# A change to a kernel

A Trainium2 kernel in raw Bass. Each change is traced through the code before it is run; then its result is given, and at the end why.

## The inputs

From the reference program:

~~~python
kernel_name = 'mk_prb_d1_jaxref_r8_34d001'
_drawn_inputs = setup_inputs
def setup_inputs(seed: int=0):
    np.random.seed(seed)
    _w = jnp.asarray
    def _L0_attn_setup():
        import jax, jax.numpy as jnp
        import numpy as np
        B, T, D = (1, 256, 512)
        H, G = (32, 8)
        HD = D // H
        REP = H // G
        KV_DIM = 2 * HD * G
        key = jax.random.key(seed)
        k0, k1, k2, k3 = jax.random.split(key, 4)
        x = jax.random.normal(k0, (B, T, D), dtype=jnp.float32)
        Wq = jax.random.normal(k1, (D, D), dtype=jnp.float32) * 0.02
        Wkv = jax.random.normal(k2, (D, KV_DIM), dtype=jnp.float32) * 0.02
        Wo = jax.random.normal(k3, (D, D), dtype=jnp.float32) * 0.02
        bo = jnp.zeros((D,), dtype=jnp.float32)
        return {'x': x, 'Wq': Wq, 'Wkv': Wkv, 'Wo': Wo, 'bo': bo}
    _L0_attn_in = _L0_attn_setup()
    def _L0_ffn_setup():
        import jax, jax.numpy as jnp
        import numpy as np
        H = 512
        I = 256
        E = 16
        TOPK = 4
        SI = 256
        key = jax.random.key(seed)
        ks = jax.random.split(key, 9)
        s = 0.02
        return {'hidden_states': jax.random.normal(ks[0], (2, 256, H), dtype=jnp.float32), 'gate_w': jax.random.normal(ks[1], (E, H), dtype=jnp.float32) * s, 'bias': jnp.zeros((E,), dtype=jnp.float32), 'Wg': jax.random.normal(ks[2], (E, I, H), dtype=jnp.float32) * s, 'Wu': jax.random.normal(ks[3], (E, I, H), dtype=jnp.float32) * s, 'Wd': jax.random.normal(ks[4], (E, H, I), dtype=jnp.float32) * s, 'Sg': jax.random.normal(ks[5], (SI, H), dtype=jnp.float32) * s, 'Su': jax.random.normal(ks[6], (SI, H), dtype=jnp.float32) * s, 'Sd': jax.random.normal(ks[7], (H, SI), dtype=jnp.float32) * s}
    _L0_ffn_in = _L0_ffn_setup()
    _d = {'L0_attn_x': _L0_attn_in['x'], 'L0_attn_Wq': _L0_attn_in['Wq'], 'L0_attn_Wkv': _L0_attn_in['Wkv'], 'L0_attn_Wo': _L0_attn_in['Wo'], 'L0_attn_bo': _L0_attn_in['bo'], 'L0_ffn_gate_w': _L0_ffn_in['gate_w'], 'L0_ffn_bias': _L0_ffn_in['bias'], 'L0_ffn_Wg': _L0_ffn_in['Wg'], 'L0_ffn_Wu': _L0_ffn_in['Wu'], 'L0_ffn_Wd': _L0_ffn_in['Wd'], 'L0_ffn_Sg': _L0_ffn_in['Sg'], 'L0_ffn_Su': _L0_ffn_in['Su'], 'L0_ffn_Sd': _L0_ffn_in['Sd']}
    _x0 = _d['L0_attn_x']
    _d['L0_attn_x'] = jax.random.normal(jax.random.fold_in(jax.random.key(seed), 1), (4, 256, 512), dtype=_x0.dtype)
    del _x0
    return _d
def setup_inputs(seed=0):
    import zlib
    import numpy as np
    out = dict(_drawn_inputs(seed))
    spreads = {'L0_attn_bo': (0.0, 0.1), 'L0_ffn_bias': (0.0, 0.53)}
    factors = {'L0_attn_Wq': 8.0,
     'L0_ffn_gate_w': 4.329,
     'L0_ffn_Wg': 3.313,
     'L0_ffn_Wu': 3.262,
     'L0_ffn_Wd': 3.241}
    for name, (base, spread) in spreads.items():
        noise = np.random.default_rng([zlib.crc32(name.encode()), seed]).standard_normal(out[name].shape)
        drawn = base * np.exp(spread * noise) if base else spread * noise
        out[name] = jnp.asarray(drawn.astype(out[name].dtype))
    for name, factor in factors.items():
        out[name] = (out[name] * factor).astype(out[name].dtype)
    return out
~~~

## The kernel

This version passes the check below. Parts that the changes do not touch are left out, as marked.

~~~python
from contextlib import ExitStack
import concourse.bass as bass
from concourse import mybir
F32 = mybir.dt.float32
F32R = mybir.dt.float32r
BF16 = mybir.dt.bfloat16
F16 = mybir.dt.float16
I32 = mybir.dt.int32
ALU = mybir.AluOpType
ACT = mybir.ActivationFunctionType
AX = mybir.AxisListType
P = 128
B, T, D = 4, 256, 512
NTOK = B * T
NT = NTOK // P
KD = D // P
H, G = 32, 8
HD = D // H
REP = H // G
QT = T // P
NE, TOPK, FI = 16, 4, 256
FK = FI // P
NSLOT = (TOPK * NTOK + (NE - TOPK) + NE * (P - 1)) // P
BESIDE = ((0, 1), (2,), (3,), (4, 5), (6,), (7, 8), (9,), (10, 11))
SPS = sum(len(s) for s in BESIDE)
assert B * SPS == NSLOT + 1 and SPS % 2 == 0
NCOL = 1 + NSLOT
WCOLS = KD * 2 * FI + FK * D
GUC = KD * 2 * FI
PARTS = (slice(0, GUC), slice(GUC, WCOLS))
HALVES = (slice(0, GUC // 2), slice(GUC // 2, GUC))
STEPS = HALVES + PARTS[1:]
VG = G * HD + NE
TERMS = ((0, 0), (1, 0), (2, 0), (0, 1), (1, 1), (0, 2))
QROWS = len(TERMS) * HD
MROWS = 2
VCOL = 3 * HD + 1
QF = H * HD // P
UNITS = 2 + 2 * B
EARLY = 4
MAXIMA_AT = {2: 0, 3: 1, 4: 2, 5: 3}
SHARED = 1
SCALE = HD ** -0.5
BIG = 1.0e30
EPS = 1e-5
class Steps:
    def __init__(self, eng, sem):
        self.eng, self.sem, self.n = eng, sem, 0
    def did(self, instruction):
        instruction.then_inc(self.sem, 1)
        self.n += 1
    def wait(self):
        self.eng.wait_ge(self.sem, self.n)
def block_program(nc, x, wqk, wvg, wo, bo, ebias, wexp, out):
    xn_rows = nc.dram_tensor("xn_rows", [NTOK + P, D], F32, kind="Internal").ap()
    q_parts = nc.dram_tensor("q_parts", [B, HD, 3, H, T], BF16, kind="Internal").ap()
    k_parts = nc.dram_tensor("k_parts", [HD, 3, G, NTOK], BF16, kind="Internal").ap()
    ctx = ExitStack()
    with ctx:
        def sb(name, shape, dt):
            return ctx.enter_context(nc.sbuf_tensor(name, shape, dt))
        def sem(name):
            return ctx.enter_context(nc.semaphore(name))
# ... lines 64 to 67 left out
        wqk_sb = sb("wqk_sb", [P, KD, (H + G) * HD], F32)
# ... lines 69 to 87 left out
        xgT = sb("xgT", [P, 2, 2, KD, P], F32R)
        th = sb("th", [P, 2, FI], F32)
        zh = sb("zh", [P, FI], F32)
        zz = sb("zz", [P, 2, FI], F32)
        zT = sb("zT", [P, 2, 2, FK, P], F32R)
# ... lines 93 to 105 left out
        negmT = sb("negmT", [MROWS * QT * H // 2, P], BF16)
# ... lines 107 to 123 left out
        where = sb("where", [P, 3, NCOL], I32)
# ... lines 125 to 144 left out
        q_packs = (q_pack[:, :, :], xT[:, :, :].rearrange("p k n -> p (k n)").bitcast(BF16).rearrange("p (h t) -> p h t", h=H))
        k_packs = (k_pack[:, :, :], wqk_sb[:, :, :].rearrange("p k n -> p (k n)")[:, 0:G * T // 2].bitcast(BF16)
                   .rearrange("p (g t) -> p g t", g=G))
        val = vg_sb[:, :, 0:G * HD].rearrange("p t (g d) -> p t g d", g=G)
        val_part = [v_pack[:, :, :, c * HD:(c + 1) * HD] for c in range(3)]
        psum = ctx.enter_context(nc.psum_tensor("psum", [P, 8, 512], F32))
        def bank(i, cols=512):
            return psum[:, i, 0:cols]
        def sems(names):
# ... lines 154 to 164 left out
        w_ready, w_high, w_low = (w_ready_high_low[i:i + 2] for i in (0, 2, 4))
# ... lines 166 to 175 left out
        y_out = [sem(f"y_out{i}") for i in range(2)]
        xn_stored = [sem(f"xn_stored{i}") for i in range(2)]
        parts_out = [sem(f"parts_out{i}") for i in range(2)]
        packed = [sem(f"packed{i}") for i in range(2)]
        packed_next, ones_next = sem("packed_next"), sem("ones_next")
        def arrivals(e):
            return e // 2 + 1 + e % 2
        PACK = 6 * 16
# ... lines 184 to 186 left out
            return 32 + 32 * (u // 2)
        def unit_bank(u):
            return min(u, 3) if u != EARLY else 0
        U1 = NT + 1
        GU, XT, DN, PV = 5, 6, 7, 4
        ZB, NM = 3, PV
        WO = (PV, 3)
        TRB = (0, 1, GU, XT)
        block = ctx.enter_context(nc.Block())
        def pack_half(eng, half, b):
            heads = slice(H // 2 * half, H // 2 * (half + 1))
            groups = slice(G // 2 * half, G // 2 * (half + 1))
            for part, (first, terms) in enumerate(((0, 3), (3, 2), (5, 1))):
                rows = slice(HD * first, HD * (first + terms))
                eng.dma_start(q_pack[rows, heads, :].rearrange("r h t -> r (h t)"),
                              q_parts[b, :, 0:terms, heads, :].rearrange("r c h t -> r c (h t)")).then_inc(packed[half], 16)
                eng.dma_start(k_pack[rows, groups, :].rearrange("r c t -> r (c t)"),
                              k_parts[:, part, 2 * b + half, :].rearrange("r (a n) -> r a n", a=1)
                              .broadcast_to([HD, terms, NTOK])).then_inc(packed[half], 16)
        def pack_one(eng, i, b):
            part, first, terms = ((0, 0, 3), (1, 3, 2), (2, 5, 1))[i // 2]
            rows = slice(HD * first, HD * (first + terms))
            if i % 2 == 0:
                eng.dma_start(q_packs[b % 2][rows].rearrange("r h t -> r (h t)"),
                              q_parts[b, :, 0:terms, :, :].rearrange("r c h t -> r c (h t)")).then_inc(packed_next, 16)
            else:
                eng.dma_start(k_packs[b % 2][rows].rearrange("r c t -> r (c t)"),
                              k_parts[:, part, 2 * b:2 * b + 2, :].rearrange("r (c a) n -> r c (a n)", c=1)
                              .broadcast_to([HD, terms, 2 * NTOK])).then_inc(packed_next, 16)
# ... lines 216 to 294 left out
        def _(pool):
# ... lines 296 to 367 left out
            def rows_of(s):
                return bass.IndirectOffsetOnAxis(ap=tab[:, s + 1, 0:1].bitcast(I32), axis=0)
# ... lines 370 to 378 left out
                for block_ in (first, second):
                    nc.gpsimd.affine_select(out=block_, in_=block_, compare_op=ALU.is_ge, fill=0.0, base=0,
                                            pattern=[[0, REP], [1, P]], channel_multiplier=-1).then_inc(masked, 1)
            def add_rows(b, j):
                s, par = SPS * b + (j - 1), 1 - j % 2
                pool.wait_ge(y_sb, s + 3)
                pool.wait_ge(y_out[1 - par], 8 * SPS * b + 16 * ((j + 1) // 2 + 1))
                if j == 0:
                    pool.wait_ge(att_out, 16 * b + 16)
                nc.gpsimd.indirect_dma_start(out=out, out_offset=rows_of(s), in_=ysb[:, par, :], in_offset=None,
                                             compute_op=ALU.add).then_inc(y_out[par], 16)
            def down_low(place, number):
                pool.wait_ge(w_high[1], number)
                nc.gpsimd.tensor_tensor(wsplit[:, place, 1, PARTS[1]], wraw[:, place, PARTS[1]],
                                        wsplit[:, place, 0, PARTS[1]].bitcast(F32), ALU.subtract).then_inc(w_low[1], 1)
            def first_in(s):
                return pool.value_load(where[0:1, 2, s + 1:s + 2], min_val=0, max_val=NE)
            def down_low_of(number):
                with pool.If(number > 0):
                    down_low(bass.ds((number + 1) % 2, 1), number)
                pool.end_ifs()
            def add_attention(b):
                pool.wait_ge(att_sb, QT * b + (QT + 1))
                pool.wait_ge(y_out[0], 8 * SPS * b + (8 * SPS + 16))
                pool.dma_start(out[T * b:T * (b + 1), :].rearrange("(t p) d -> p t d", p=P), att[:, :, :],
                               accum_op=ALU.add).then_inc(att_out, 16)
            def sequence(b, last):
                for g in range(G):
                    causal(b, g)
                    for j in BESIDE[g]:
                        if not (last and j + 3 >= SPS - 1):
                            gather(SPS * b + (j + 3), 1 - j % 2, SPS * b + (j + 2))
                        s = SPS * b + j
                        if 0 < s < NSLOT:
                            down_low_of(first_in(s))
                        add_rows(b, j)
                add_attention(b)
            pool.wait_ge(proj_ps, UNITS)
            pool.wait_ge(lo_done, UNITS)
            nc.gpsimd.memset(k_packs[1][QROWS:P], 1.0).then_inc(ones_next, 1)
            gather(0, 0, None)
            gather(1, 1, None)
            gather(2, 0, 1)
            pool.wait_ge(ones_next, 1)
            down_low(0, 1)
            pool.wait_ge(att_out, 16)
            for each in stored:
                pool.wait_ge(each, 8 * NT)
# ... lines 427 to 430 left out
        def _(act):
            S = nc.scalar.activation
# ... lines 433 to 460 left out
            def high_part(u):
                act.wait_ge(proj_ps, u + 1)
                if u >= 2:
                    act.wait_ge(parts_out[u % 2], units_out(u - 2))
                S(parts[:, 0, unit_parts(u), :], bank(unit_bank(u)).rearrange("p (f t) -> p f t", f=2),
                  ACT.Copy).then_inc(hi_done, 1)
            def middle_part(u):
                act.wait_ge(rem_done, u + 1)
                S(parts[:, 1, unit_parts(u), :], rest[u % 2].rearrange("p (f t) -> p f t", f=2),
                  ACT.Copy).then_inc(mid_done, 1)
            ws_high_part(2)
            for u in range(EARLY):
                high_part(u)
                middle_part(u)
            def tanh(n, par):
                act.wait_ge(gu_ps, n + 1 - (n >= U1) if isinstance(n, int) else n)
                if not isinstance(n, int) or n >= 2:
                    act.wait_ge(z_done, n - 1)
                S(th[:, par, :], bank(GU, FI), ACT.Tanh, scale=0.5).then_inc(th_done, 1)
            def z_high(n, par, source=ZB):
                act.wait_ge(zt_ps, n + 1)
                S(zT[:, par, 0, :, :], bank(source, FI).rearrange("p (k n) -> p k n", k=FK),
                  ACT.Copy).then_inc(zt_high, 1)
            def x_high(s, par):
                act.wait_ge(xt_ps, s + 1)
                S(xgT[:, par, 0, :, :], bank(XT).rearrange("p (k n) -> p k n", k=KD), ACT.Copy).then_inc(xt_high, 1)
            def weights_high(place, number, cols, part):
                act.wait_ge(w_ready[part], number)
                S(wsplit[:, place, 0, cols], wraw[:, place, cols], ACT.Copy).then_inc(w_high[part], 1)
            def first_in(s):
                return act.value_load(where[0:1, 2, s + 1:s + 2], min_val=0, max_val=NE)
            def gate_up_high(number):
                with act.If(number > 0):
                    place = bass.ds((number + 1) % 2, 1)
                    weights_high(place, number, HALVES[0], 0)
                    weights_high(place, number, HALVES[1], 0)
                act.end_ifs()
            def down_high(number):
                with act.If(number > 0):
                    weights_high(bass.ds((number + 1) % 2, 1), number, PARTS[1], 1)
                act.end_ifs()
            def y_evac(b, j):
                s, par = SPS * b + (j - 1), 1 - j % 2
                act.wait_ge(dn_ps, s + (U1 + 1))
                act.wait_ge(y_out[par], 8 * SPS * b + 16 * (j // 2 + 1))
                S(ysb[:, par, :], bank(DN), ACT.Copy, scale=tab[:, s + 1, 1:2]).then_inc(y_sb, 1)
            def minus_maxima(idx, half):
                act.wait_ge(nmT_ps, idx + 1)
                S(negmT[:, :], psum[0:MROWS * QT * H // 2, NM if idx else 2, 0:P], ACT.Copy).then_inc(nmT_sb, 1)
                act.wait_ge(nmT_sb, idx + 1)
                act.dma_start(q_packs[idx // 2 % 2][QROWS:QROWS + MROWS, H // 2 * half:H // 2 * (half + 1), :]
                              .rearrange("p h (q c) -> p (h q) c", q=QT),
                              negmT[:, :]).then_inc(nm_in, 16)
            def value_part(c):
                if c:
                    act.wait_ge(v_rest, c)
                S(val_part[c], val, ACT.Copy).then_inc(v_high if c < 2 else v_ready, 1)
            for n in range(NT):
                if n:
# ... lines 520 to 543 left out
            def numerators(b, g):
                act.wait_ge(st_ps, G * b + g + 1)
                act.wait_ge(lo16_done, G * b + g + 1)
                S(pexp[:, g % 2, :], psum[:, 0:3, :].rearrange("p a n -> p (a n)"), ACT.Exp,
                  scale=SCALE).then_inc(exp_done, 1)
            def high16(b, g):
                act.wait_ge(masked, 2 * (G * b + g + 1))
                act.wait_ge(pv_ps, G * b + g + 1)
                S(phi[:, g % 2, :], pexp[:, g % 2, :], ACT.Copy).then_inc(hi16_done, 1)
            def context_evac(b):
                for qt in range(QT):
                    act.wait_ge(ct_ps, QT * b + qt + 1)
                    S(ctxT[:, qt, :, :], bank(qt).rearrange("p (k n) -> p k n", k=KD), ACT.Copy).then_inc(ct_sb, 1)
            def sequence(b, last, ahead):
                for g in range(G):
                    numerators(b, g)
                    for j in BESIDE[g]:
                        s, par = SPS * b + j, j % 2
                        here, number = ahead
                        z_high(s + (U1 - 1), 1 - par)
                        if s + 1 < NSLOT:
                            x_high(s + 1, 1 - par)
                            gate_up_high(number)
                        if j == BESIDE[g][-1] and (g == 3 or g == 7 and not last):
                            minus_maxima(2 * b + (g // 4 + 1), 1 - g // 4)
                        if s < NSLOT:
                            tanh(s + U1, par)
                        ahead = number, first_in(s + 2) if s + 2 < NSLOT else None
                        if j == BESIDE[g][0]:
                            high16(b, g)
                        if 0 < s < NSLOT:
                            down_high(here)
                        y_evac(b, j)
                        if 0 < b < B - 1 and j < 6:
                            pack_one(act, j, b + 1)
                context_evac(b)
                return ahead
            ahead = None, first_in(1)
            for b in range(B):
                ahead = sequence(b, b == B - 1, ahead)
        @block.vector
        def _(dve):
            own = Steps(dve, dve_step)
            V = nc.vector
# ... lines 588 to 612 left out
            def xs_low_part(n):
                dve.wait_ge(xs_high, n + 1)
                V.tensor_tensor(xgT[:, n % 2, 1, :, :], xT[:, :, n * P:(n + 1) * P],
                                xgT[:, n % 2, 0, :, :].bitcast(F32), ALU.subtract).then_inc(xs_low, 1)
            def ws_low_part(i):
                dve.wait_ge(ws_high, i + 1)
                V.tensor_tensor(wsplit[:, SHARED, 1, STEPS[i]], wraw[:, 1, STEPS[i]], wsplit[:, SHARED, 0, STEPS[i]].bitcast(F32),
                                ALU.subtract).then_inc(ws_low, 1)
            def remainder(u):
# ... lines 622 to 624 left out
                V.tensor_tensor(rest[u % 2].rearrange("p (f t) -> p f t", f=2),
                                bank(unit_bank(u)).rearrange("p (f t) -> p f t", f=2),
                                parts[:, 0, unit_parts(u), :], ALU.subtract).then_inc(rem_done, 1)
            V.memset(negm[:, :, :, :, :], 0.0).then_inc(ones_set, 1)
            xs_low_part(0)
            xs_low_part(1)
            ws_low_part(0)
            def gated(n, par):
                dve.wait_ge(th_done, n + 1 - (n >= U1) if isinstance(n, int) else n)
                if not isinstance(n, int) or n:
                    dve.wait_ge(z_done, n)
                own.did(V.scalar_tensor_tensor(out=zh[:, :], in0=th[:, par, :], scalar=1.0, in1=bank(GU, FI),
                                               op0=ALU.add, op1=ALU.mult))
                own.wait()
                if not isinstance(n, int) or n >= 2:
                    dve.wait_ge(zt_ps, n - 1)
                V.scalar_tensor_tensor(out=zz[:, par, :], in0=zh[:, :], scalar=0.5, in1=psum[:, GU, FI:2 * FI],
                                       op0=ALU.mult, op1=ALU.mult).then_inc(z_done, 1)
            def over_experts(a):
                return a.rearrange("p (t a) -> p t a", a=1).broadcast_to([P, NT, NE])
# ... lines 645 to 734 left out
            def slot_experts():
# ... lines 736 to 744 left out
                op(V.tensor_tensor(sexp_i[:, 1, 1:NCOL], sexp_i[:, 0, 1:NCOL], sexp_i[:, 0, 0:NCOL - 1], ALU.subtract))
                V.tensor_tensor(where[:, 2, :], where[:, 1, :], sexp_i[:, 1, :], ALU.mult).then_inc(slots_known, 1)
            def shared_out(n):
                dve.wait_ge(dn_ps, n + 1)
                dve.wait_ge(base_in[n % 2], 16 * (n // 2 + 1))
                if n >= 2:
                    dve.wait_ge(stored[n % 2], 16 * (n // 2))
                V.tensor_tensor(ysb[:, n % 2, :], base[:, n % 2, :], bank(DN), ALU.add).then_inc(shared_done, 1)
            def z_low(n, par, source=ZB):
                dve.wait_ge(zt_high, n + 1)
                V.tensor_tensor(zT[:, par, 1, :, :], bank(source, FI).rearrange("p (k n) -> p k n", k=FK),
                                zT[:, par, 0, :, :].bitcast(F32), ALU.subtract).then_inc(zt_sb, 1)
            def maxima(m, g):
                for qt in range(QT):
                    dve.wait_ge(max_ps, QT * m + qt + 1)
                    s_ = (psum[:, 1:3, :] if qt else psum[:, 0:1, :]).rearrange("p a (r n) -> p (a r) n", n=(qt + 1) * P)
                    V.tensor_reduce(negm[:, g // 4, 0, REP * (g % 4):REP * (g % 4) + REP, qt], s_, AX.X, ALU.max,
                                    negate=True).then_inc(negm_done, 1)
                if g % 4 == 3:
                    dve.wait_ge(negm_done, QT * (m + 1))
                    whole, remainder = (negm[:, g // 4, c].rearrange("p h q -> p (h q)") for c in range(MROWS))
                    op(V.tensor_copy(negm_b[:, :], whole))
                    V.tensor_tensor(remainder, whole, negm_b[:, :], ALU.subtract).then_inc(negm_split, 1)
            def x_low(s, par):
                dve.wait_ge(xt_high, s + 1)
                V.tensor_tensor(xgT[:, par, 1, :, :], bank(XT).rearrange("p (k n) -> p k n", k=KD),
                                xgT[:, par, 0, :, :].bitcast(F32), ALU.subtract).then_inc(xt_sb, 1)
# ... lines 772 to 797 left out
            z_low(NT - 1, 1, ZB)
            x_low(0, 0)
            shared_out(NT - 1)
            dve.wait_ge(zt_ps, NT)
            dve.wait_ge(z_done, NT)
            V.memset(zz[:, 1, :], 0.0).then_inc(z_done, 1)
            def first_in(s):
                return dve.value_load(where[0:1, 2, s + 1:s + 2], min_val=0, max_val=NE)
            def gate_up_low(number):
                with dve.If(number > 0):
                    gu_low(bass.ds((number + 1) % 2, 1), number, 0)
                    gu_low(bass.ds((number + 1) % 2, 1), number, 1)
                dve.end_ifs()
            def low16(b, g):
                dve.wait_ge(hi16_done, G * b + g + 1)
                V.tensor_tensor(plo[:, g % 2, :], pexp[:, g % 2, :], phi[:, g % 2, :], ALU.subtract).then_inc(lo16_done, 1)
            def context(b, g):
                i = G * b + g
                dve.wait_ge(pv_ps, i + 3)
                sums = bank(PV, QT * REP * VCOL).rearrange("p (c n) -> p c n", c=QT * REP)
                own.did(V.reciprocal(den[:, :], sums[:, :, VCOL - 1]))
                V.tensor_reduce(csum[:, :, :], sums[:, :, 0:3 * HD].rearrange("p c (j d) -> p c d j", j=3), AX.X,
                                ALU.add).then_inc(csum_done, 1)
                own.wait()
                dve.wait_ge(csum_done, i + 2)
                V.tensor_tensor(ctxs[:, :, g * REP * HD:(g + 1) * REP * HD].rearrange("p a (r d) -> p a r d", r=REP),
                                csum[:, :, :].rearrange("p (a r) d -> p a r d", a=QT),
                                den[:, :].rearrange("p (a r c) -> p a r c", a=QT, c=1).broadcast_to([P, QT, REP, HD]),
                                ALU.mult).then_inc(ctx_done, 1)
                dve.wait_ge(ctx_done, i + 1)
            def attention_out(b):
                for qt in range(QT):
                    dve.wait_ge(wo_ps, QT * b + qt + 1)
                    if qt == 0:
                        dve.wait_ge(att_out, 16 * b + 16)
                    V.tensor_tensor(att[:, qt, :], bank(WO[qt]), bo_sb[:, :], ALU.add).then_inc(att_sb, 1)
            def sequence(b, last, number):
                for g in range(G):
                    for j in BESIDE[g]:
                        s = SPS * b + j
                        z_low(s + (U1 - 1), 1 - j % 2)
                        if s + 1 < NSLOT:
                            x_low(s + 1, 1 - j % 2)
                            gate_up_low(number)
                        if s < NSLOT:
                            gated(s + U1, j % 2)
                        number = first_in(s + 2) if s + 2 < NSLOT else None
                        if j == BESIDE[g][0] and not (last and g >= 4):
                            maxima(G * b + (g + 4), (g + 4) % G)
                        if j == BESIDE[g][0]:
                            if g:
                                context(b, g - 1)
                            low16(b, g)
                    if g == G - 1:
                        context(b, g)
                attention_out(b)
                return number
            dve.wait_ge(slots_known, 1)
            number = first_in(1)
            for b in range(B):
                number = sequence(b, b == B - 1, number)
        @block.tensor
        def _(pe):
            MM, TR = nc.tensor.matmul, nc.tensor.transpose
# ... lines 862 to 913 left out
            def split_weights(place, part, c):
                if isinstance(place, int):
                    return wsplit[:, place, part, c:c + 512]
                return wsplit[:, bass.ds(place, 1), part, c:c + 512].rearrange("p a n -> p (a n)")
            def split_product(dst, lhs, place, first_col, tiles):
                products = [(k, a, w) for k in range(tiles) for a, w in ((0, 0), (0, 1), (1, 0))]
                for m, (k, a, w) in enumerate(products):
                    c = first_col + k * 512
                    last = MM(dst, lhs(a, k), split_weights(place, w, c),
                              start=m == 0, stop=m == len(products) - 1)
                return last
            def gate_up(par, place):
                split_product(bank(GU), lambda a, k: xgT[:, par, a, k, :], place, 0, KD).then_inc(gu_ps, 1)
            def z_transpose(n, par, to=ZB):
                pe.wait_ge(z_done, n + 1)
                for k in range(FK):
                    last = TR(psum[:, to, k * P:(k + 1) * P], zz[:, par, k * P:(k + 1) * P], ident[:, :])
                last.then_inc(zt_ps, 1)
            def down(n, par, place):
                pe.wait_ge(zt_sb, n + 1)
                split_product(bank(DN), lambda a, k: zT[:, par, a, k, :], place, GUC, FK).then_inc(dn_ps, 1)
            def scores_for_max(b, m, g):
                for qt in range(QT):
# ... lines 937 to 947 left out
            def maxima_transpose(steps, half, to=NM):
                pe.wait_ge(negm_split, steps // 4)
                TR(psum[0:MROWS * QT * H // 2, to, 0:P], negm[:, half].rearrange("p c h q -> p (c h q)"),
                   ident[:, :]).then_inc(nmT_ps, 1)
            def rows_transpose(s, par, count):
                pe.wait_ge(xg_in[par], count)
                if not isinstance(s, int) or s:
                    pe.wait_ge(xt_sb, s)
                for k in range(KD):
                    last = TR(psum[:, XT, k * P:(k + 1) * P], xg[:, par, k * P:(k + 1) * P], ident[:, :])
                last.then_inc(xt_ps, 1)
            pe.wait_ge(ws_low, 2)
            for n in range(NT):
# ... lines 961 to 989 left out
                                      start=False, stop=m == NT * TOPK - 1, skip_group_check=True)
                    last.then_inc(table_ps, 1)
                if n == 6:
                    maxima_transpose(4, 0, 2)
                if n:
                    pe.wait_ge(ws_low, 3)
                    if n >= 2:
                        pe.wait_ge(shared_done, n - 1)
                    down(n - 1, (n - 1) % 2, SHARED)
            rows_transpose(0, 0, 16)
            pe.wait_ge(rem_done, UNITS)
            z_transpose(NT - 1, 1, ZB)
            pe.wait_ge(shared_done, NT - 1)
            down(NT - 1, 1, SHARED)
            def scores(b, g, max_steps):
                h0 = REP * g
                pe.wait_ge(exp_done, G * b + g + 1)
                pe.wait_ge(negm_done, 2 * max_steps)
                if g % 4 == 0:
                    pe.wait_ge(nm_in, 16 * (2 * b + g // 4 + 1))
                if g == 0:
                    pe.wait_ge(att_sb, QT * b + 1)
                rows = slice(0, QROWS + MROWS)
                for pr in range(2):
                    MM(psum[:, pr, :], k_packs[b % 2][rows, g, 0:P], q_packs[b % 2][rows, h0 + 2 * pr:h0 + 2 * pr + 2, :],
                       start=True, stop=True)
                MM(psum[:, 2, :], k_packs[b % 2][rows, g, P:T], q_packs[b % 2][rows, h0:h0 + REP, P:T],
                   start=True, stop=True).then_inc(st_ps, 1)
            def weighted(b, g):
                i = G * b + g
                pe.wait_ge(lo16_done, i + 3)
                pe.wait_ge(csum_done, i + 1)
                for qt in range(QT):
                    for r in range(REP):
                        c = (qt * REP + r) * VCOL
                        parts = [(p_, kt) for kt in range(qt + 1) for p_ in (phi, plo)]
                        for m, (p_, kt) in enumerate(parts):
                            col = r * T + qt * P if kt == 0 else 2 * 512 + r * P
                            last = MM(psum[:, PV, c:c + VCOL], p_[:, g % 2, col:col + P],
                                      v_pack[:, QT * (g % B) + kt, 2 * b + g // B, 0:VCOL],
                                      start=m == 0, stop=m == len(parts) - 1, skip_group_check=True)
                last.then_inc(pv_ps, 1)
            def output_projection(b, nm_count):
                pe.wait_ge(ctx_done, G * (b + 1))
                pe.wait_ge(exp_done, G * (b + 1) + 1)
                for qt in range(QT):
                    for k in range(KD):
                        last = TR(psum[:, qt, k * P:(k + 1) * P], ctxs[:, qt, k * P:(k + 1) * P], ident[:, :])
                    last.then_inc(ct_ps, 1)
                pe.wait_ge(nmT_sb, nm_count)
                if b == 0:
                    pe.wait_ge(wo_in, 16)
                for qt in range(QT):
                    pe.wait_ge(ct_sb, QT * b + qt + 1)
                    for k in range(KD):
                        last = MM(bank(WO[qt]), ctxT[:, qt, k, :], wo_sb[:, k, :], start=k == 0, stop=k == KD - 1)
                    last.then_inc(wo_ps, 1)
            pe.wait_ge(slots_known, 1)
            pe.wait_ge(v_ready, 1)
            pe.wait_ge(shared_done, NT)
            def sequence(b, last, before):
                s0 = SPS * b
                def expert_of(s):
                    number = pe.value_load(where[0:1, 1, s + 1:s + 2], min_val=1, max_val=NE)
                    return (number + 1) % 2, number
                prev = expert_of(s0 - 1) if b == 0 else before
                ahead = expert_of(s0)
                for g in range(G):
                    scores(b, g, G * b + (min(g + 4, G) if last else g + 4))
                    for j in BESIDE[g]:
                        s, first = s0 + j, j == BESIDE[g][0]
                        real = not (last and j == SPS - 1)
                        place, number = ahead
                        z_transpose(s + (U1 - 1), 1 - j % 2)
                        if not (last and j + 1 >= SPS - 1):
                            rows_transpose(s + 1, 1 - j % 2, 8 * SPS * b + 16 * ((j + 1) // 2 + 1))
                        if j == BESIDE[g][-1] and (g == 3 or g == 7 and not last):
                            pe.wait_ge(csum_done, G * b + g + 1)
                            maxima_transpose(G * b + (g + 5), 1 - g // 4)
                        if real:
                            pe.wait_ge(w_low[0], 2 * number)
                            pe.wait_ge(xt_sb, s + 1)
                            gate_up(j % 2, place)
                            if j < SPS - (2 if last else 1):
                                ahead = expert_of(s + 1)
                        if first and not (last and g >= 4):
                            pe.wait_ge(exp_done, G * b + g + 2)
                            if b == 0 and g == 0:
                                pe.wait_ge(packed[1], PACK)
                            if g == 4:
                                pe.wait_ge(packed_next, PACK * (b + 1))
                            if b == 0 and g == 4:
                                pe.wait_ge(ones_next, 1)
                            scores_for_max(b, G * b + (g + 4), (g + 4) % G)
                        pe.wait_ge(w_low[1], prev[1])
                        pe.wait_ge(y_sb, s + 1)
                        down(s + (U1 - 1), 1 - j % 2, prev[0])
                        if first:
                            if g:
                                weighted(b, g - 1)
                        elif g == G - 1:
                            if not last:
                                pe.wait_ge(nmT_sb, 2 * b + 3)
                            weighted(b, g)
                        if real:
                            prev = place, number
                output_projection(b, 2 * b + (2 if last else 3))
                return prev
            before = None
            for b in range(B):
                before = sequence(b, b == B - 1, before)
def kernel(**inputs):
    import concourse.bacc as bacc
    import numpy as np
# ... lines 1104 to 1111 left out
    down = np.concatenate([a["L0_ffn_Wd"], a["L0_ffn_Sd"][None]])
# ... lines 1113 to 1126 left out
    args = [nc.dram_tensor(name, v.shape, mybir.dt.from_np(v.dtype), kind="ExternalInput").ap() for name, v in laid.items()]
    out = nc.dram_tensor("out", (NTOK + P, D), F32, kind="ExternalOutput").ap()
# ... lines 1129 to 1132 left out
~~~

## The check

Each version is built for the chip and then run in the instruction-level simulator with its race detector on. The run must end, and the outputs must be finite and agree with the reference within bounds. A version can fail by a data race, a semaphore race, a deadlock, NaN or inf, wrong values, a read of memory that it has not written, or a refusal by the build. The simulator fills memory that was never written with NaN and refuses most reads of bytes that still belong to an earlier tile. The race detector takes semaphore waits and drains, with what follows from them, as order. Queue order serves between TensorE's matmuls and transposes, except in the row-tile case below; on another engine it does not order a compute instruction's write after an earlier compute instruction's read, whatever the distance. It also counts as data races, when nothing orders them, two engines on one PSUM bank and 32-partition quadrant, reads included; two matmuls from different row tiles of one tiling mode into one bank and quadrant; and two Pool instructions in which different Q7 cores both read or both write the same 16 partitions, the cores being counted from each operand's start partition. A wait on an engine's compute instruction covers its earlier compute instructions. Most reads of SBUF or PSUM bytes last written under another tensor's name are refused, padding included.

## Change 1, to the kernel above

~~~diff
--- before.py
+++ after.py
@@ -145,6 +145,8 @@
         q_packs = (q_pack[:, :, :], xT[:, :, :].rearrange("p k n -> p (k n)").bitcast(BF16).rearrange("p (h t) -> p h t", h=H))
         k_packs = (k_pack[:, :, :], wqk_sb[:, :, :].rearrange("p k n -> p (k n)")[:, 0:G * T // 2].bitcast(BF16)
                    .rearrange("p (g t) -> p g t", g=G))
+        zf = (wqk_sb[:, :, :].rearrange("p k n -> p (k n)")[:, G * T // 2:G * T // 2 + 2 * FI]
+              .rearrange("p (a k n) -> p a k n", a=2, k=FK))
         val = vg_sb[:, :, 0:G * HD].rearrange("p t (g d) -> p t g d", g=G)
         val_part = [v_pack[:, :, :, c * HD:(c + 1) * HD] for c in range(3)]
         psum = ctx.enter_context(nc.psum_tensor("psum", [P, 8, 512], F32))
@@ -177,7 +179,7 @@
         xn_stored = [sem(f"xn_stored{i}") for i in range(2)]
         parts_out = [sem(f"parts_out{i}") for i in range(2)]
         packed = [sem(f"packed{i}") for i in range(2)]
-        packed_next, ones_next = sem("packed_next"), sem("ones_next")
+        packed_next, ones_next, z_out = sem("packed_next"), sem("ones_next"), sem("z_out")
         def arrivals(e):
             return e // 2 + 1 + e % 2
         PACK = 6 * 16
@@ -187,10 +189,10 @@
             return 32 + 32 * (u // 2)
         def unit_bank(u):
             return min(u, 3) if u != EARLY else 0
-        U1 = NT + 1
         GU, XT, DN, PV = 5, 6, 7, 4
-        ZB, NM = 3, PV
-        WO = (PV, 3)
+        GUB = (GU, 3)
+        ZB, NM = 3, 2
+        WO = (PV, 2)
         TRB = (0, 1, GU, XT)
         block = ctx.enter_context(nc.Block())
         def pack_half(eng, half, b):
@@ -379,12 +381,12 @@
                 for block_ in (first, second):
                     nc.gpsimd.affine_select(out=block_, in_=block_, compare_op=ALU.is_ge, fill=0.0, base=0,
                                             pattern=[[0, REP], [1, P]], channel_multiplier=-1).then_inc(masked, 1)
-            def add_rows(b, j):
-                s, par = SPS * b + (j - 1), 1 - j % 2
-                pool.wait_ge(y_sb, s + 3)
-                pool.wait_ge(y_out[1 - par], 8 * SPS * b + 16 * ((j + 1) // 2 + 1))
-                if j == 0:
-                    pool.wait_ge(att_out, 16 * b + 16)
+            def add_rows(s):
+                par = s % 2
+                pool.wait_ge(y_sb, s + 2)
+                pool.wait_ge(y_out[1 - par], 16 + (16 * ((s - 1) // 2 + 1) if s else 0))
+                if s % SPS == SPS - 2 and s < NSLOT - 1:
+                    pool.wait_ge(att_out, 16 * (s // SPS + 1) + 16)
                 nc.gpsimd.indirect_dma_start(out=out, out_offset=rows_of(s), in_=ysb[:, par, :], in_offset=None,
                                              compute_op=ALU.add).then_inc(y_out[par], 16)
             def down_low(place, number):
@@ -399,7 +401,8 @@
                 pool.end_ifs()
             def add_attention(b):
                 pool.wait_ge(att_sb, QT * b + (QT + 1))
-                pool.wait_ge(y_out[0], 8 * SPS * b + (8 * SPS + 16))
+                newest = min(SPS * b + (SPS - 3), NSLOT - 1) if b < B - 1 else NSLOT - 1
+                pool.wait_ge(y_out[newest % 2], 16 + 16 * (newest // 2 + 1))
                 pool.dma_start(out[T * b:T * (b + 1), :].rearrange("(t p) d -> p t d", p=P), att[:, :, :],
                                accum_op=ALU.add).then_inc(att_out, 16)
             def sequence(b, last):
@@ -411,7 +414,10 @@
                         s = SPS * b + j
                         if 0 < s < NSLOT:
                             down_low_of(first_in(s))
-                        add_rows(b, j)
+                        if s >= 2:
+                            add_rows(s - 2)
+                if last:
+                    add_rows(NSLOT - 1)
                 add_attention(b)
             pool.wait_ge(proj_ps, UNITS)
             pool.wait_ge(lo_done, UNITS)
@@ -473,14 +479,22 @@
                 high_part(u)
                 middle_part(u)
             def tanh(n, par):
-                act.wait_ge(gu_ps, n + 1 - (n >= U1) if isinstance(n, int) else n)
-                if not isinstance(n, int) or n >= 2:
+                act.wait_ge(gu_ps, n + 1)
+                if n >= 2:
                     act.wait_ge(z_done, n - 1)
-                S(th[:, par, :], bank(GU, FI), ACT.Tanh, scale=0.5).then_inc(th_done, 1)
+                S(th[:, par, :], bank(GUB[par] if n >= NT else GU, FI), ACT.Tanh, scale=0.5).then_inc(th_done, 1)
             def z_high(n, par, source=ZB):
                 act.wait_ge(zt_ps, n + 1)
                 S(zT[:, par, 0, :, :], bank(source, FI).rearrange("p (k n) -> p k n", k=FK),
                   ACT.Copy).then_inc(zt_high, 1)
+            def z_rows(s):
+                par = s % 2
+                act.wait_ge(zt_ps, NT + s + 1)
+                if s >= 2:
+                    act.wait_ge(zt_sb, NT + s - 1)
+                S(zf[:, par, :, :], bank(DN, FI).rearrange("p (k n) -> p k n", k=FK), ACT.Copy).then_inc(z_out, 1)
+                act.wait_ge(z_out, s + 1)
+                S(zT[:, par, 0, :, :], zf[:, par, :, :], ACT.Copy).then_inc(zt_high, 1)
             def x_high(s, par):
                 act.wait_ge(xt_ps, s + 1)
                 S(xgT[:, par, 0, :, :], bank(XT).rearrange("p (k n) -> p k n", k=KD), ACT.Copy).then_inc(xt_high, 1)
@@ -499,14 +513,14 @@
                 with act.If(number > 0):
                     weights_high(bass.ds((number + 1) % 2, 1), number, PARTS[1], 1)
                 act.end_ifs()
-            def y_evac(b, j):
-                s, par = SPS * b + (j - 1), 1 - j % 2
-                act.wait_ge(dn_ps, s + (U1 + 1))
-                act.wait_ge(y_out[par], 8 * SPS * b + 16 * (j // 2 + 1))
+            def y_evac(s):
+                par = s % 2
+                act.wait_ge(dn_ps, NT + s + 1)
+                act.wait_ge(y_out[par], 16 + 16 * (s // 2))
                 S(ysb[:, par, :], bank(DN), ACT.Copy, scale=tab[:, s + 1, 1:2]).then_inc(y_sb, 1)
             def minus_maxima(idx, half):
                 act.wait_ge(nmT_ps, idx + 1)
-                S(negmT[:, :], psum[0:MROWS * QT * H // 2, NM if idx else 2, 0:P], ACT.Copy).then_inc(nmT_sb, 1)
+                S(negmT[:, :], psum[0:MROWS * QT * H // 2, NM, 0:P], ACT.Copy).then_inc(nmT_sb, 1)
                 act.wait_ge(nmT_sb, idx + 1)
                 act.dma_start(q_packs[idx // 2 % 2][QROWS:QROWS + MROWS, H // 2 * half:H // 2 * (half + 1), :]
                               .rearrange("p h (q c) -> p (h q) c", q=QT),
@@ -556,26 +570,32 @@
                     S(ctxT[:, qt, :, :], bank(qt).rearrange("p (k n) -> p k n", k=KD), ACT.Copy).then_inc(ct_sb, 1)
             def sequence(b, last, ahead):
                 for g in range(G):
-                    numerators(b, g)
                     for j in BESIDE[g]:
                         s, par = SPS * b + j, j % 2
                         here, number = ahead
-                        z_high(s + (U1 - 1), 1 - par)
+                        if j == BESIDE[g][0]:
+                            numerators(b, g)
                         if s + 1 < NSLOT:
                             x_high(s + 1, 1 - par)
-                            gate_up_high(number)
+                        if s:
+                            z_rows(s - 1)
                         if j == BESIDE[g][-1] and (g == 3 or g == 7 and not last):
                             minus_maxima(2 * b + (g // 4 + 1), 1 - g // 4)
+                        if s + 1 < NSLOT:
+                            gate_up_high(number)
                         if s < NSLOT:
-                            tanh(s + U1, par)
+                            tanh(NT + s, par)
                         ahead = number, first_in(s + 2) if s + 2 < NSLOT else None
                         if j == BESIDE[g][0]:
                             high16(b, g)
+                        if s >= 2:
+                            y_evac(s - 2)
                         if 0 < s < NSLOT:
                             down_high(here)
-                        y_evac(b, j)
                         if 0 < b < B - 1 and j < 6:
                             pack_one(act, j, b + 1)
+                if last:
+                    y_evac(NSLOT - 1)
                 context_evac(b)
                 return ahead
             ahead = None, first_in(1)
@@ -630,15 +650,16 @@
             xs_low_part(1)
             ws_low_part(0)
             def gated(n, par):
-                dve.wait_ge(th_done, n + 1 - (n >= U1) if isinstance(n, int) else n)
-                if not isinstance(n, int) or n:
+                source = GUB[par] if n >= NT else GU
+                dve.wait_ge(th_done, n + 1)
+                if n:
                     dve.wait_ge(z_done, n)
-                own.did(V.scalar_tensor_tensor(out=zh[:, :], in0=th[:, par, :], scalar=1.0, in1=bank(GU, FI),
+                own.did(V.scalar_tensor_tensor(out=zh[:, :], in0=th[:, par, :], scalar=1.0, in1=bank(source, FI),
                                                op0=ALU.add, op1=ALU.mult))
                 own.wait()
-                if not isinstance(n, int) or n >= 2:
+                if n >= 2:
                     dve.wait_ge(zt_ps, n - 1)
-                V.scalar_tensor_tensor(out=zz[:, par, :], in0=zh[:, :], scalar=0.5, in1=psum[:, GU, FI:2 * FI],
+                V.scalar_tensor_tensor(out=zz[:, par, :], in0=zh[:, :], scalar=0.5, in1=psum[:, source, FI:2 * FI],
                                        op0=ALU.mult, op1=ALU.mult).then_inc(z_done, 1)
             def over_experts(a):
                 return a.rearrange("p (t a) -> p t a", a=1).broadcast_to([P, NT, NE])
@@ -754,6 +775,11 @@
                 dve.wait_ge(zt_high, n + 1)
                 V.tensor_tensor(zT[:, par, 1, :, :], bank(source, FI).rearrange("p (k n) -> p k n", k=FK),
                                 zT[:, par, 0, :, :].bitcast(F32), ALU.subtract).then_inc(zt_sb, 1)
+            def z_rest(s):
+                par = s % 2
+                dve.wait_ge(zt_high, NT + s + 1)
+                V.tensor_tensor(zT[:, par, 1, :, :], zf[:, par, :, :], zT[:, par, 0, :, :].bitcast(F32),
+                                ALU.subtract).then_inc(zt_sb, 1)
             def maxima(m, g):
                 for qt in range(QT):
                     dve.wait_ge(max_ps, QT * m + qt + 1)
@@ -798,9 +824,6 @@
             z_low(NT - 1, 1, ZB)
             x_low(0, 0)
             shared_out(NT - 1)
-            dve.wait_ge(zt_ps, NT)
-            dve.wait_ge(z_done, NT)
-            V.memset(zz[:, 1, :], 0.0).then_inc(z_done, 1)
             def first_in(s):
                 return dve.value_load(where[0:1, 2, s + 1:s + 2], min_val=0, max_val=NE)
             def gate_up_low(number):
@@ -834,22 +857,25 @@
             def sequence(b, last, number):
                 for g in range(G):
                     for j in BESIDE[g]:
-                        s = SPS * b + j
-                        z_low(s + (U1 - 1), 1 - j % 2)
+                        s, first = SPS * b + j, j == BESIDE[g][0]
                         if s + 1 < NSLOT:
                             x_low(s + 1, 1 - j % 2)
+                        if not first and g:
+                            context(b, g - 1)
+                        if first and not (last and g >= 4):
+                            maxima(G * b + (g + 4), (g + 4) % G)
+                        if s:
+                            z_rest(s - 1)
+                        if s + 1 < NSLOT:
                             gate_up_low(number)
                         if s < NSLOT:
-                            gated(s + U1, j % 2)
+                            gated(NT + s, j % 2)
                         number = first_in(s + 2) if s + 2 < NSLOT else None
-                        if j == BESIDE[g][0] and not (last and g >= 4):
-                            maxima(G * b + (g + 4), (g + 4) % G)
-                        if j == BESIDE[g][0]:
-                            if g:
+                        if first:
+                            low16(b, g)
+                            if g and len(BESIDE[g]) == 1:
                                 context(b, g - 1)
-                            low16(b, g)
-                    if g == G - 1:
-                        context(b, g)
+                context(b, G - 1)
                 attention_out(b)
                 return number
             dve.wait_ge(slots_known, 1)
@@ -924,6 +950,13 @@
                 return last
             def gate_up(par, place):
                 split_product(bank(GU), lambda a, k: xgT[:, par, a, k, :], place, 0, KD).then_inc(gu_ps, 1)
+            def gate_up_half(par, place, half):
+                for k in range(KD // 2 * half, KD // 2 * (half + 1)):
+                    for a, w in ((0, 0), (0, 1), (1, 0)):
+                        last = MM(bank(GUB[par]), xgT[:, par, a, k, :], split_weights(place, w, k * 512),
+                                  start=k == 0 and a == w == 0, stop=k == KD - 1 and a == 1, skip_group_check=True)
+                if half:
+                    last.then_inc(gu_ps, 1)
             def z_transpose(n, par, to=ZB):
                 pe.wait_ge(z_done, n + 1)
                 for k in range(FK):
@@ -990,12 +1023,17 @@
                                       start=False, stop=m == NT * TOPK - 1, skip_group_check=True)
                     last.then_inc(table_ps, 1)
                 if n == 6:
-                    maxima_transpose(4, 0, 2)
+                    maxima_transpose(4, 0)
                 if n:
                     pe.wait_ge(ws_low, 3)
                     if n >= 2:
                         pe.wait_ge(shared_done, n - 1)
                     down(n - 1, (n - 1) % 2, SHARED)
+            pe.wait_ge(slots_known, 1)
+            def expert_of(s):
+                number = pe.value_load(where[0:1, 1, s + 1:s + 2], min_val=1, max_val=NE)
+                return (number + 1) % 2, number
+            expert = {0: expert_of(0)}
             rows_transpose(0, 0, 16)
             pe.wait_ge(rem_done, UNITS)
             z_transpose(NT - 1, 1, ZB)
@@ -1044,34 +1082,22 @@
                     for k in range(KD):
                         last = MM(bank(WO[qt]), ctxT[:, qt, k, :], wo_sb[:, k, :], start=k == 0, stop=k == KD - 1)
                     last.then_inc(wo_ps, 1)
-            pe.wait_ge(slots_known, 1)
             pe.wait_ge(v_ready, 1)
             pe.wait_ge(shared_done, NT)
-            def sequence(b, last, before):
+            def sequence(b, last, expert):
                 s0 = SPS * b
-                def expert_of(s):
-                    number = pe.value_load(where[0:1, 1, s + 1:s + 2], min_val=1, max_val=NE)
-                    return (number + 1) % 2, number
-                prev = expert_of(s0 - 1) if b == 0 else before
-                ahead = expert_of(s0)
                 for g in range(G):
-                    scores(b, g, G * b + (min(g + 4, G) if last else g + 4))
                     for j in BESIDE[g]:
-                        s, first = s0 + j, j == BESIDE[g][0]
-                        real = not (last and j == SPS - 1)
-                        place, number = ahead
-                        z_transpose(s + (U1 - 1), 1 - j % 2)
-                        if not (last and j + 1 >= SPS - 1):
-                            rows_transpose(s + 1, 1 - j % 2, 8 * SPS * b + 16 * ((j + 1) // 2 + 1))
-                        if j == BESIDE[g][-1] and (g == 3 or g == 7 and not last):
-                            pe.wait_ge(csum_done, G * b + g + 1)
-                            maxima_transpose(G * b + (g + 5), 1 - g // 4)
-                        if real:
+                        s, first, par = s0 + j, j == BESIDE[g][0], j % 2
+                        if first:
+                            scores(b, g, G * b + (min(g + 4, G) if last else g + 4))
+                        if s + 1 < NSLOT:
+                            rows_transpose(s + 1, 1 - par, 8 * SPS * b + 16 * ((j + 1) // 2 + 1))
+                        if s < NSLOT:
+                            place, number = expert[s]
                             pe.wait_ge(w_low[0], 2 * number)
                             pe.wait_ge(xt_sb, s + 1)
-                            gate_up(j % 2, place)
-                            if j < SPS - (2 if last else 1):
-                                ahead = expert_of(s + 1)
+                            gate_up_half(par, place, 0)
                         if first and not (last and g >= 4):
                             pe.wait_ge(exp_done, G * b + g + 2)
                             if b == 0 and g == 0:
@@ -1081,23 +1107,33 @@
                             if b == 0 and g == 4:
                                 pe.wait_ge(ones_next, 1)
                             scores_for_max(b, G * b + (g + 4), (g + 4) % G)
-                        pe.wait_ge(w_low[1], prev[1])
-                        pe.wait_ge(y_sb, s + 1)
-                        down(s + (U1 - 1), 1 - j % 2, prev[0])
+                        if j == BESIDE[g][-1] and (g == 3 or g == 7 and not last):
+                            maxima_transpose(G * b + (g + 5), 1 - g // 4)
+                        if s:
+                            pe.wait_ge(y_sb, s - 1)
+                            z_transpose(NT + s - 1, 1 - par, DN)
+                        if s < NSLOT:
+                            gate_up_half(par, place, 1)
+                        if s + 1 < NSLOT:
+                            expert[s + 1] = expert_of(s + 1)
+                        if s >= 2:
+                            place, number = expert.pop(s - 2)
+                            pe.wait_ge(w_low[1], number)
+                            pe.wait_ge(z_out, s)
+                            down(NT + s - 2, par, place)
                         if first:
                             if g:
                                 weighted(b, g - 1)
                         elif g == G - 1:
-                            if not last:
-                                pe.wait_ge(nmT_sb, 2 * b + 3)
                             weighted(b, g)
-                        if real:
-                            prev = place, number
+                if last:
+                    place, number = expert.pop(NSLOT - 1)
+                    pe.wait_ge(w_low[1], number)
+                    pe.wait_ge(y_sb, NSLOT)
+                    down(NT + NSLOT - 1, (NSLOT - 1) % 2, place)
                 output_projection(b, 2 * b + (2 if last else 3))
-                return prev
-            before = None
             for b in range(B):
-                before = sequence(b, b == B - 1, before)
+                sequence(b, b == B - 1, expert)
 def kernel(**inputs):
     import concourse.bacc as bacc
     import numpy as np
~~~

### Trace

1. The diff in order.
   - `zf`: a float32 view of `wqk_sb`, columns 1024 to 1536, with new semaphore `z_out`.
   - `U1` goes. `GUB = (5, 3)`, `NM = 2`, `WO = (4, 2)`.
   - Pool: `add_rows(s)` runs two slots late; its `y_out`, `y_sb` and `att_out` counts are rewritten, as is the wait in `add_attention`.
   - ACT: `tanh` reads `GUB[par]`; `z_rows` evacuates DN into `zf`, then `zT`; `y_evac(s)` is recounted; the sequence is reordered.
   - DVE: `gated` reads `GUB`, `z_rest` reads `zf`, the dummy memset of `zz` goes, and `context` and `maxima` move.
   - PE: `gate_up_half`, z transposes into DN, `down` two slots late, `expert` dictionary, earlier `slots_known` wait, moved `maxima_transpose`, dropped `csum_done` and `nmT_sb` waits.

2. `zf` bounds: `wqk_sb` has 4*40*16 = 2560 float32 per partition. `k_packs[1]` takes 0:1024 and `zf` 1024:1536, so the two are disjoint and under the same tensor name. The first write is `z_rows(0)`, after `zt_ps >= 9`; PE issues that transpose after all its projections, so the old weights have been read. No space grows.

3. Do the counts survive the removed dummy slot? The old `z_transpose(8)` used the dummy's `z_done` 9. Now `gated(8)`, slot 0, makes `z_done` 9. `gu_ps`, `th_done`, `zt_ps`, `zt_high`, `zt_sb` and `dn_ps` all start at NT = 8, and slot s makes each 8+s+1. The new waits `n + 1` and `NT + s + 1` match.

4. `y_sb` and `y_out`: the setup that primes them is left out. The old first trip needed `y_sb >= 1` before the dummy down, and 16 on both `y_out` before any scatter, so both are primed. `y_evac(s)` makes `y_sb` s+2, which `add_rows(s)` awaits. `y_evac(0)` and `y_evac(1)` wait for 16, the same first-use wait that the old code made for each `ysb` half. `y_evac(2)` waits for 32, after `add_rows(0)`. `add_rows(1)` waits for `y_out[0] >= 32`; `add_rows(2)` for `y_out[1] >= 32`. These match.

5. Output accumulation: block 0 reaches `add_rows(9)`; `add_attention(0)` then waits for `y_out[1] >= 16+16*5 = 96`, which is slots 1,3,5,7,9. Slot 8 is behind slot 9's wait. `add_rows(10)` comes in block 1 and waits for `att_out >= 32`, which `add_attention(0)` gives. Slots 22 and 34 wait for 48 and 64. Slot 46 skips that wait and precedes the last `add_attention`, which waits for `y_out[0] >= 16+16*24`. No two accumulates overlap unordered.

6. Bank DN now holds both z and y. At trip s, PE waits `y_sb >= s-1`, meaning `y_evac(s-3)`, the reader of the last product there. It transposes z of s-1, waits `z_out >= s`, then runs `down` for s-2. At s=1 the wait is 0, but `shared_done >= NT` covers the earlier read; at s=2 it is 1, the primed value. At s=47 z of 46 is transposed and slot 45 goes down. The final down waits `y_sb >= 47`, which `y_evac(45)` makes. Only ACT reads DN in this phase, so DN has no conflict between two reading engines.

7. `zf` and `zT` reuse: `z_rows(s)` waits `zt_sb >= NT+s-1`, which is `z_rest(s-2)`. That DVE instruction itself waited for ACT's own second copy, so ACT's write after its earlier read is ordered by semaphore. `z_out >= s+1` orders the read after write. The `zT` half was last read by down s-2, issued at trip s; the transpose of s comes at trip s+1, and `zt_ps` covers it. The low half follows through `zt_high`.

8. Banks 5 and 3: at trip s, `gate_up_half(…,0)` overwrites the bank of s-2. PE's trip s-1 waited `z_done` for s-2, after both readers. At s=1, bank 3 was the shared ZB; `down(NT-1)` waited `zt_sb >= 8`. At s=0, bank 5 is freed by `z_done >= 8`. Between halves PE writes only banks 0 to 2 and DN as far as printed (`scores_for_max` is partly left out, its readers use 0 to 2). `start` is set only once, so the `has_written` bits of the bank stay for the second half, as the Trainium skill's PSUM page describes for one open group. The stop falls on the last product.

9. Bank 2 for maxima transposes: `maxima_transpose` waits `negm_split`, behind all reads of `maxima`; the exponent reader is covered by `exp_done` before `scores_for_max`. The next `scores` at g=4 or 0 waits `nm_in`, behind `negmT`'s evacuation. `output_projection` waits `nmT_sb` 2b+3 (2b+2 in the last block) and `exp_done` before writing bank 2; the next block's `scores` waits `att_sb` past both evacuations. The dropped `csum_done` and `nmT_sb` waits guarded PV, no longer used for this.

10. Could delayed downs meet overwritten weights? An expert starting at slot s reuses the place of one whose last slot is at most s-2. `down_high(here)` now follows `y_evac(s-2)`, whose `dn_ps` wait is that very down. Pool's low part follows `w_high`. At s=1, place 1 is the shared one; `z_rows(0)` waited a transpose after `down(NT-1)`. For gate weights, `x_high(s+1)` waits `rows_transpose(s+1)`, issued after the gate product of s-1. The same wait protects `xgT`.

11. Deadlock, trip s: PE scores, rows, half 0, maxima scores, z(s-1), half 1, down(s-2), weighted. ACT runs numerators, x_high, z_rows, then gate weights and tanh. Each dependency points to an earlier item of the trip or to an earlier trip. DVE's `context` in a two-slot group waits for `weighted` of the preceding trip; `weighted(7)` at j=11 needs `context(6)`, which DVE runs early in that trip. Single groups run `context` after `low16`, and `z_done` was given already. Pool's `add_rows(s-2)` needs that trip's `y_evac`, which does not depend on it. No cycle.

12. Early `slots_known`: `slot_experts` is defined before `z_low(NT-1)`, and its call lies in the left-out lines before it, since the following lines are contiguous until DVE's own wait on that semaphore. What those lines wait on is not visible; no printed line shows a cycle. Dictionary: at trip s entry s is read, s+1 added, s-2 popped; 46 is popped last.

13. `zz`: without the memset, `gated(9)` waits `zt_ps >= 8` before overwriting `zz[1]`; `gated(8)` waits `zt_ps >= 7` for `zz[0]`. `zh` is guarded by `z_done >= n`.

14. Every count and bank traced closes. The riskiest new access is the sharing of DN; `pe.wait_ge(z_out, s)` with `pe.wait_ge(y_sb, s - 1)` closes it. Remaining risk lies in left-out priming lines and the moved `slots_known` wait. The forecast is a pass.

Verdict before the run: it passes the check (chance of passing: 82 in 100).

### Result

The version passed the check.

## Why change 1 passed

A near version deadlocked:

~~~text
DeadlockException: Deadlock detected!
simulate(): machine quiescent with 5 timeline(s) still parked — deadlock:
  Core 0: PL waits for an instruction of its own.
  The program has branches, so an instruction said to be still to come may never run.
  Core 0: PL is stuck at I-2799 (RegisterMove, just before kernel.py:390): att_out (Sem170) is 64 and must be >= 80. PL I-2803 (DMACopy, kernel.py:406) would add 16, but comes 3 instructions after this wait, on the same engine.
  Core 0: SP is stuck at I-18823 (EventSemaphore): barrier_Pool_Activation_PE_DVE_SP_release (Sem97) is 0 and must be >= 1. PL I-18826 (EventSemaphore) would add 4, but comes 7 instructions after I-2799, where PL is stuck.
[cut]
~~~

From that version to this one:

~~~diff
--- before.py
+++ after.py
@@ -386,5 +386,5 @@
                 pool.wait_ge(y_sb, s + 2)
                 pool.wait_ge(y_out[1 - par], 16 + (16 * ((s - 1) // 2 + 1) if s else 0))
-                if s % SPS == SPS - 2:
+                if s % SPS == SPS - 2 and s < NSLOT - 1:
                     pool.wait_ge(att_out, 16 * (s // SPS + 1) + 16)
                 nc.gpsimd.indirect_dma_start(out=out, out_offset=rows_of(s), in_=ysb[:, par, :], in_offset=None,
~~~

The easiest place to break is the Pool scatter that now runs two slots late. In `add_rows(s)`, the scatters of slots 10, 22 and 34 (`s % SPS == SPS - 2`) follow the attention accumulate of their block: they wait for `att_out` at 32, 48 and 64. Each of those scatters comes in the next block's sequence, after `add_attention`, so the increment precedes the wait.

NSLOT is 47, so slot 46 also leaves remainder 10 by 12. Its scatter is issued under `if last:`, before `add_attention(b)`. There the formula gives 16 * (3 + 1) + 16 = 80. The priming 16 and three accumulates give 64.

The near version's message shows exactly this: Pool stuck with `att_out` 64 against 80, and its own later DMACopy the instruction that "would add 16". The message does not name the slot; the arithmetic does.

The rule comes from code and message: a wait cannot be met by an increment that its own engine issues only later. `s < NSLOT - 1` removes that one wait. Order is kept: slot 34 has already waited for the third accumulate, and the last `add_attention` waits for slot 46 through `y_out[newest % 2]`, at 16 + 16 * 24 = 400.

On a chip. No chip run of this version is shown, and a pass in the simulator leaves that open.

The trace in hindsight. The forecast was right. Step 5 decided it: "Slot 46 skips that wait and precedes the last `add_attention`", which is the line the near version lacked, though step 14 ranked the sharing of bank DN as the riskier place.

Step 6 leaves one link unwritten: at trip 2 the transpose into DN is ordered after `z_rows(0)` by `z_done`, since `gated` waits for `th_done` of a `tanh` that ACT issues after `z_rows(0)`.

Step 4 (priming) and step 12 (the moved `slots_known` wait) rested on left-out lines, step 8 in part. The clean run settles in the simulator that the priming suffices and that the early wait closes no cycle.

To carry over. When a scatter is delayed across a block boundary, compute its wait for the last block too, and check that the increment it needs is not issued later by the same engine.
